# Reworked wait-value computation on the sync queue and reordered layer-norm, softmax-division and query-residue steps on the vector engine

A Trainium2 kernel in raw Bass, reviewed for correctness before it was run.

## The reference

~~~python
import numpy as np
import jax
import jax.numpy as jnp
def _softmax(x, axis=-1):
    return jax.nn.softmax(x, axis=axis)
def _gelu(x):
    return jax.nn.gelu(x, approximate=True)
def _silu(x):
    return jax.nn.silu(x)
def _sigmoid(x):
    return jax.nn.sigmoid(x)
def _layernorm(x, axis=-1, eps=1e-05):
    m = jnp.mean(x, axis=axis, keepdims=True)
    v = jnp.var(x, axis=axis, keepdims=True)
    return (x - m) / jnp.sqrt(v + eps)
def _scatter_add(tgt, idx, src, axis=0):
    return tgt.at[idx].add(src)
def _segment_sum(src, seg, n):
    return jax.ops.segment_sum(src, seg, n)
kernel_name = 'mk_xattn_seq_d1_seqx_r2_0a0028'
def setup_inputs(seed: int=0):
    np.random.seed(seed)
    _w = jnp.asarray
    def _rec_inputs():
        import jax
        import jax.numpy as jnp
        _rk = jax.random.key(seed)
        x = -0.0002928 + 1 * jax.random.normal(jax.random.fold_in(_rk, 1), (16, 512, 512), jnp.float32)
        _lenS = 512 - jax.random.randint(jax.random.fold_in(_rk, 7), (16,), 0, max(1, 512 // 4) + 1, jnp.int32)
        _lenS2 = 77 - jax.random.randint(jax.random.fold_in(_rk, 8), (16,), 0, max(1, 77 // 4) + 1, jnp.int32)
        _ctx_1024P = jax.random.normal(jax.random.fold_in(_rk, 11), (16, 16, 512), jnp.float32)
        _ctx_1024c = jax.random.dirichlet(jax.random.fold_in(_rk, 511), 0.3 * jnp.ones((16,), jnp.float32), (16, 77))
        _ctx_1024t = jnp.einsum('bsk,bkd->bsd', _ctx_1024c, _ctx_1024P)
        _ctx_1024t = _ctx_1024t * jax.lax.rsqrt(jnp.mean(jnp.square(_ctx_1024t)) + 1e-12) * 0.953939
        ctx_1024 = -1.39393e-06 + 0.999914 * (_ctx_1024t + 0.3 * jax.random.normal(jax.random.fold_in(_rk, 611), (16, 77, 512), jnp.float32))
        return (x, ctx_1024)
    x, ctx_1024 = _rec_inputs()
    def _L0_xattn_setup():
        import jax, jax.numpy as jnp
        import numpy as np
        D_MODEL = 512
        NUM_HEADS = 16
        D_K = D_MODEL // NUM_HEADS
        def _layer_norm(x, gamma, beta, eps=1e-05):
            mu = jnp.mean(x, axis=-1, keepdims=True)
            var = jnp.mean(jnp.square(x - mu), axis=-1, keepdims=True)
            return (x - mu) * jax.lax.rsqrt(var + eps) * gamma + beta
        key = jax.random.key(seed)
        ks = jax.random.split(key, 12)
        B, S = (2, 1024)
        s = 1.0 / np.sqrt(D_MODEL)
        inp = {'query': jax.random.normal(ks[0], (B, S, D_MODEL), jnp.float32), 'key': jax.random.normal(ks[1], (B, S, D_MODEL), jnp.float32), 'value': jax.random.normal(ks[2], (B, S, D_MODEL), jnp.float32), 'Wq': jax.random.normal(ks[3], (D_MODEL, D_MODEL), jnp.float32) * s, 'bq': jnp.zeros((D_MODEL,), jnp.float32), 'Wk': jax.random.normal(ks[4], (D_MODEL, D_MODEL), jnp.float32) * s, 'bk': jnp.zeros((D_MODEL,), jnp.float32), 'Wv': jax.random.normal(ks[5], (D_MODEL, D_MODEL), jnp.float32) * s, 'bv': jnp.zeros((D_MODEL,), jnp.float32), 'Wo': jax.random.normal(ks[6], (D_MODEL, D_MODEL), jnp.float32) * s, 'bo': jnp.zeros((D_MODEL,), jnp.float32), 'ln_gamma': jnp.ones((D_MODEL,), jnp.float32), 'ln_beta': jnp.zeros((D_MODEL,), jnp.float32)}
        return inp
    _L0_xattn_all = _L0_xattn_setup()
    _L0_xattn_in = {k: v for k, v in _L0_xattn_all.items() if k in ('Wq', 'bq', 'Wk', 'bk', 'Wv', 'bv', 'Wo', 'bo', 'ln_gamma', 'ln_beta')}
    del _L0_xattn_all
    return {'x': x, 'ctx_1024': ctx_1024, 'L0_xattn_Wq': _L0_xattn_in['Wq'], 'L0_xattn_bq': _L0_xattn_in['bq'], 'L0_xattn_Wk': _L0_xattn_in['Wk'], 'L0_xattn_bk': _L0_xattn_in['bk'], 'L0_xattn_Wv': _L0_xattn_in['Wv'], 'L0_xattn_bv': _L0_xattn_in['bv'], 'L0_xattn_Wo': _L0_xattn_in['Wo'], 'L0_xattn_bo': _L0_xattn_in['bo'], 'L0_xattn_ln_gamma': _L0_xattn_in['ln_gamma'], 'L0_xattn_ln_beta': _L0_xattn_in['ln_beta']}
def reference(x, ctx_1024, L0_xattn_Wq, L0_xattn_bq, L0_xattn_Wk, L0_xattn_bk, L0_xattn_Wv, L0_xattn_bv, L0_xattn_Wo, L0_xattn_bo, L0_xattn_ln_gamma, L0_xattn_ln_beta):
    import jax
    import jax.numpy as jnp
    def _L0_xattn_ref(query, key, value, Wq, bq, Wk, bk, Wv, bv, Wo, bo, ln_gamma, ln_beta):
        import jax, jax.numpy as jnp
        import numpy as np
        D_MODEL = 512
        NUM_HEADS = 16
        D_K = D_MODEL // NUM_HEADS
        def _layer_norm(x, gamma, beta, eps=1e-05):
            mu = jnp.mean(x, axis=-1, keepdims=True)
            var = jnp.mean(jnp.square(x - mu), axis=-1, keepdims=True)
            return (x - mu) * jax.lax.rsqrt(var + eps) * gamma + beta
        B, S, _ = query.shape
        def split_heads(x):
            return x.reshape(B, -1, NUM_HEADS, D_K).transpose(0, 2, 1, 3)
        Q = split_heads(query @ Wq + bq)
        K = split_heads(key @ Wk + bk)
        V = split_heads(value @ Wv + bv)
        scores = jnp.einsum('bhqd,bhkd->bhqk', Q, K) / np.sqrt(D_K).astype(np.float32)
        attn = jax.nn.softmax(scores, axis=-1)
        ctx = jnp.einsum('bhqk,bhkd->bhqd', attn, V)
        ctx = ctx.transpose(0, 2, 1, 3).reshape(B, S, D_MODEL)
        out = ctx @ Wo + bo
        return _layer_norm(out + query, ln_gamma, ln_beta)
    x = _L0_xattn_ref(x, ctx_1024, ctx_1024, L0_xattn_Wq, L0_xattn_bq, L0_xattn_Wk, L0_xattn_bk, L0_xattn_Wv, L0_xattn_bv, L0_xattn_Wo, L0_xattn_bo, L0_xattn_ln_gamma, L0_xattn_ln_beta)
    return x
_drawn_inputs = setup_inputs
def setup_inputs(seed=0):
    import zlib
    import numpy as np
    out = dict(_drawn_inputs(seed))
    spreads = {'L0_xattn_bq': (0.0, 0.397),
     'L0_xattn_bk': (0.0, 0.8),
     'L0_xattn_bv': (0.0, 0.1),
     'L0_xattn_bo': (0.0, 0.1),
     'L0_xattn_ln_gamma': (1.0, 0.2),
     'L0_xattn_ln_beta': (0.0, 0.1)}
    factors = {}
    for name, (base, spread) in spreads.items():
        noise = np.random.default_rng([zlib.crc32(name.encode()), seed]).standard_normal(out[name].shape)
        drawn = base * np.exp(spread * noise) if base else spread * noise
        out[name] = jnp.asarray(drawn.astype(out[name].dtype))
    for name, factor in factors.items():
        out[name] = (out[name] * factor).astype(out[name].dtype)
    return out
~~~

## The kernel before

This version passed the check below.

~~~python
from contextlib import ExitStack
import concourse.bass as bass
from concourse import mybir
F32 = mybir.dt.float32
F32R = mybir.dt.float32r
ALU = mybir.AluOpType
ACT = mybir.ActivationFunctionType
AX_X = mybir.AxisListType.X
P = 128
D = 512
KC = D // P
DK = 32
HC = P // DK
NCH = D // P
HALF = 2 * HC
PAIR = 2 * NCH
EPS = 1e-5
LAG_SPLIT = -4
LAG_LOAD_X = -5
LAG_ROWMAX = 1
LAG_PV = 5
LAG_SCORE = 4
LAG_OUT = 9
LAG_NORM = 10
LAG_STORE = 11
class Slot:
    def __init__(self, u, k):
        self.u, self.k = u, k
    def back(self, lag):
        return Slot(self.u, self.k - lag)
    def over(self, d, plus=0, times=1):
        return self.u * (PAIR // d * times) + (self.k // d + plus) * times
    def valid(self, n):
        return not isinstance(self.u, int) or 0 <= PAIR * self.u + self.k < n
def at_least(engine, sem, value):
    if not isinstance(value, int) or value > 0:
        engine.wait_ge(sem, value)
def project_context(nc, a, keep, kh_dram, kl_dram, v_dram, B, S2):
    NK = B * S2
    NT = 3
    cuts = [0] + [(NK * (i + 1) // NT + 1) // 2 * 2 for i in range(NT - 1)] + [NK]
    tiles_k = [(c, cuts[i], cuts[i + 1]) for c in range(KC) for i in range(NT)]
    tiles_v = [(r, min(P, NK - r)) for r in range(0, NK, P)]
    with ExitStack() as ctx:
        def sb(name, shape, dt):
            return ctx.enter_context(nc.sbuf_tensor(name, shape, dt))
        def sem(name):
            return ctx.enter_context(nc.semaphore(name))
        cx = sb("cx", [P, KC, NK], F32)
        cxh, cxl = sb("cxh", [P, KC, NK], F32R), sb("cxl", [P, KC, NK], F32R)
        w_raw = {n: sb(f"w{n}_raw", [P, KC, D], F32) for n in "kvqo"}
        wkh, wkl = sb("wkh", [P, KC, D], F32R), sb("wkl", [P, KC, D], F32R)
        wvh, wvl = sb("wvh", [P, KC, D], F32R), sb("wvl", [P, KC, D], F32R)
        kth, ktl = sb("kth", [P, 2, NK], F32R), sb("ktl", [P, 2, NK], F32R)
        vt = sb("vt", [P, 2, D], F32)
        bv_row = sb("bv_row", [P, D], F32)
        bk_col = sb("bk_col", [P, KC], F32)
        pk = [ctx.enter_context(nc.psum_tensor(f"pk{i}", [P, D], F32)) for i in range(4)]
        pv = [ctx.enter_context(nc.psum_tensor(f"pvv{i}", [P, D], F32)) for i in range(2)]
        loaded = [sem(f"loaded_{n}") for n in ("cx", "wk", "wv", "wq", "wo")]
        biases_in = sem("biases_in")
        high_ready, low_ready = sem("high_ready"), sem("low_ready")
        k_summed, k_high_out, k_low_out = sem("k_summed"), sem("k_high_out"), sem("k_low_out")
        v_summed, v_out = sem("v_summed"), sem("v_out")
        k_stored = [sem(f"k_stored{i}") for i in range(2)]
        v_stored = [sem(f"v_stored{i}") for i in range(2)]
        splits = [(cx, cxh, cxl), (w_raw["k"], wkh, wkl), (w_raw["v"], wvh, wvl),
                  (w_raw["q"], keep["wqh"], keep["wql"]), (w_raw["o"], keep["woh"], keep["wol"])]
        with nc.Block() as block:
            @block.sync
            def _(sp):
                sp.dma_start(cx[:], a["ctx_t"].rearrange("(c p) n -> p c n", p=P)).then_inc(loaded[0], 16)
                for i, n in enumerate("kvqo"):
                    sp.dma_start(w_raw[n][:], a["W" + n].rearrange("(c p) n -> p c n", p=P)).then_inc(loaded[1 + i], 16)
                    if i == 0:
                        sp.dma_start(bk_col[:], a["bk"]).then_inc(biases_in, 16)
                        sp.dma_start(bv_row[:], a["bv"].partition_broadcast(P)).then_inc(biases_in, 16)
                for c in range(KC):
                    sp.wait_ge(k_high_out, NT * (c + 1))
                    sp.wait_ge(k_low_out, NT * (c + 1))
                    for t, dst in ((kth, kh_dram), (ktl, kl_dram)):
                        sp.dma_start(dst[:, P * c:P * (c + 1), :].rearrange("b p k -> p b k"),
                                     t[:, c % 2, :].bitcast(F32).rearrange("p (b k) -> p b k", k=S2)
                                     ).then_inc(k_stored[c % 2], 16)
                for i, (r, n) in enumerate(tiles_v):
                    sp.wait_ge(v_out, i + 1)
                    sp.dma_start(v_dram[r:r + n, :], vt[0:n, i % 2, :]).then_inc(v_stored[i % 2], 16)
                for i in range(2):
                    sp.wait_ge(k_stored[i], 16 * KC)
                    sp.wait_ge(v_stored[i], 16 * ((len(tiles_v) + 1 - i) // 2))
            @block.scalar
            def _(act):
                def split_high(i):
                    act.wait_ge(loaded[i], 16)
                    for c in range(KC):
                        nc.scalar.copy(splits[i][1][:, c, :], splits[i][0][:, c, :]).then_inc(high_ready, 1)
                for i in range(2):
                    split_high(i)
                act.wait_ge(biases_in, 32)
                for i, (c, lo, hi) in enumerate(tiles_k):
                    act.wait_ge(k_summed, i + 1)
                    if c >= 2:
                        act.wait_ge(k_stored[c % 2], 32)
                    nc.scalar.activation(kth[:, c % 2, lo:hi], pk[i % 4][:, 0:hi - lo], ACT.Identity,
                                         bias=bk_col[:, c:c + 1]).then_inc(k_high_out, 1)
                    if i in (1, 3, 5):
                        split_high(2 + i // 2)
            @block.vector
            def _(dve):
                def split_low(i):
                    for c in range(KC):
                        dve.wait_ge(high_ready, KC * i + c + 1)
                        nc.vector.tensor_tensor(splits[i][2][:, c, :], splits[i][0][:, c, :],
                                                splits[i][1][:, c, :].bitcast(F32), ALU.subtract).then_inc(low_ready, 1)
                for i in range(2):
                    split_low(i)
                dve.wait_ge(biases_in, 32)
                for i, (c, lo, hi) in enumerate(tiles_k):
                    dve.wait_ge(k_high_out, i + 1)
                    if c >= 2:
                        dve.wait_ge(k_stored[c % 2], 32)
                    nc.vector.scalar_tensor_tensor(
                        out=ktl[:, c % 2, lo:hi], in0=pk[i % 4][:, 0:hi - lo], scalar=bk_col[:, c:c + 1],
                        in1=kth[:, c % 2, lo:hi].bitcast(F32), op0=ALU.add, op1=ALU.subtract).then_inc(k_low_out, 1)
                    if i in (1, 3, 5):
                        split_low(2 + i // 2)
                for i, (r, n) in enumerate(tiles_v):
                    dve.wait_ge(v_summed, i + 1)
                    if i >= 2:
                        dve.wait_ge(v_stored[i % 2], 16 * (i // 2))
                    nc.vector.tensor_tensor(vt[0:n, i % 2, :], pv[i % 2][0:n, :], bv_row[0:n, :],
                                            ALU.add).then_inc(v_out, 1)
            @block.tensor
            def _(pe):
                for i, (c, lo, hi) in enumerate(tiles_k):
                    if i >= 4:
                        pe.wait_ge(k_low_out, i - 3)
                    for kc in range(KC):
                        if i == 0:
                            pe.wait_ge(low_ready, KC + kc + 1)
                        for n, (w, x) in enumerate(((wkh, cxh), (wkh, cxl), (wkl, cxh))):
                            last = nc.tensor.matmul(pk[i % 4][:, 0:hi - lo], w[:, kc, P * c:P * (c + 1)], x[:, kc, lo:hi],
                                                    start=(kc == 0 and n == 0), stop=(kc == KC - 1 and n == 2))
                    last.then_inc(k_summed, 1)
                pe.wait_ge(low_ready, 3 * KC)
                for i, (r, m) in enumerate(tiles_v):
                    if i >= 2:
                        pe.wait_ge(v_out, i - 1)
                    for kc in range(KC):
                        for n, (x, w) in enumerate(((cxh, wvh), (cxh, wvl), (cxl, wvh))):
                            last = nc.tensor.matmul(pv[i % 2][0:m, :], x[:, kc, r:r + m], w[:, kc, :],
                                                    start=(kc == 0 and n == 0), stop=(kc == KC - 1 and n == 2))
                    last.then_inc(v_summed, 1)
def attend(nc, a, keep, kh_dram, kl_dram, v_dram, out, B, S, S2):
    NG = B * NCH
    QT = S // P
    NM = B * QT
    assert QT == NCH and B % 2 == 0
    SCALE = float(DK) ** -0.5
    QI = 3 * DK
    KR = QI + HALF
    wqh, wql, woh, wol, bq_col = (keep[n] for n in ("wqh", "wql", "woh", "wol", "bq_col"))
    xt_dram = a["x_t"].rearrange("b (c p) s -> (b c) p s", p=P)
    x_dram = a["x"].rearrange("b (t p) d -> (b t) p d", p=P)
    out_dram = out.rearrange("b (t p) d -> (b t) p d", p=P)
    with ExitStack() as ctx:
        def sb(name, shape, dt):
            return ctx.enter_context(nc.sbuf_tensor(name, shape, dt))
        def psum(name):
            return ctx.enter_context(nc.psum_tensor(name, [P, 512], F32))
        def sem(name):
            return ctx.enter_context(nc.semaphore(name))
        xt = sb("xt", [P, 2, S], F32)
        xh, xl = (sb(n, [P, 2, KC, S], F32R) for n in ("xh", "xl"))
        qh, ql = (sb(n, [P, 2, 2, S], F32R) for n in ("qh", "ql"))
        z = sb("z", [P, 2, HALF, S], F32R)
        ks = sb("ks", [P, 2, NCH * HC, S2], F32R)
        kb = sb("kb", [P, 2, NCH, HC * S2], F32R)
        vb = sb("vb", [P, 2, D], F32)
        nm = sb("nm", [P, 2, QT, HALF], F32)
        prob = sb("prob", [P, HC, S], F32)
        rden = sb("rden", [P, S], F32)
        cx = sb("cxt", [P, 2, S], F32)
        ch, cl = (sb(n, [P, 2, KC, S], F32R) for n in ("ch", "cl"))
        xn = sb("xn", [P, 2, D], F32)
        y = sb("y", [P, 4, D], F32)
        stats = sb("stats", [P, 4, 6], F32)
        mv = sb("mv", [P, 4, 2], F32)
        ve, rstd, nmr = (sb(n, [P, 4, 1], F32) for n in ("ve", "rstd", "nmr"))
        minus_half = sb("minus_half", [P, 1], F32)
        ident = sb("ident", [P, P], F32)
        ones = sb("ones", [P, DK], F32)
        gamma, beta, bo = (sb(n, [P, D], F32) for n in ("gamma_row", "beta_row", "bo_row"))
        p_q, p_a, p_t, p_v, p_d, p_o = (psum(n) for n in ("p_q", "p_a", "p_t", "p_v", "p_d", "p_o"))
        p_s = [psum(f"p_s{i}") for i in range(2)]
        xt_in = [sem(f"xt_in{i}") for i in range(2)]
        xn_in = [sem(f"xn_in{i}") for i in range(2)]
        kb_in = [sem(f"kb_in{i}") for i in range(2)]
        ksv_in = [sem(f"ksv_in{i}") for i in range(2)]
        z_in = [sem(f"z_in{i}") for i in range(2)]
        stored = [sem(f"stored{i}") for i in range(4)]
        rows_in = sem("rows_in")
        q_summed, a_summed, t_done, s_summed, pv_summed, o_summed = (
            sem(n) for n in ("q_summed", "a_summed", "t_done", "s_summed", "pv_summed", "o_summed"))
        xh_ready, qh_ready, shift_ready, prob_ready, ch_ready, normed = (
            sem(n) for n in ("xh_ready", "qh_ready", "shift_ready", "prob_ready", "ch_ready", "normed"))
        ql_ready, max_ready, rden_ready, cx_ready, y_ready, stats_ready, mv_ready, ve_ready, nmr_ready, const_dve = (
            sem(n) for n in ("ql_ready", "max_ready", "rden_ready", "cx_ready", "y_ready", "stats_ready",
                             "mv_ready", "ve_ready", "nmr_ready", "const_dve"))
        xl_ready, xb_ready, rstd_ready, scaled, y_done, cl_ready, const_pool, pool_zeroed = (
            sem(n) for n in ("xl_ready", "xb_ready", "rstd_ready", "scaled", "y_done", "cl_ready",
                             "const_pool", "pool_zeroed"))
        Z_DMAS, KB_DMAS, KSV_DMAS = 3 * HC, HC, 4
        def run(engine, slot):
            last_pair = (NG + LAG_STORE + PAIR - 1) // PAIR
            loop_from, loop_to = 2, NG // PAIR - 1
            for u in range(loop_from):
                for k in range(PAIR):
                    slot(Slot(u, k))
            with engine.Fori(loop_from, loop_to) as u:
                for k in range(PAIR):
                    slot(Slot(u, k))
            for u in range(loop_to, last_pair):
                for k in range(PAIR):
                    slot(Slot(u, k))
        block = ctx.enter_context(nc.Block())
        @block.sync
        def _(sp):
            def load_kb(b):
                i = b.k // NCH % 2
                at_least(sp, a_summed, b.over(NCH, -1, NCH * QT))
                src = kh_dram[b.over(NCH)]
                for j in range(HC):
                    sp.dma_start(kb[DK * j:DK * (j + 1), i, :, S2 * j:S2 * (j + 1)].bitcast(F32),
                                 src.rearrange("(c j d) k -> j d c k", j=HC, d=DK)[j]).then_inc(kb_in[i], 16)
            def load_ksv(b):
                i = b.k // NCH % 2
                at_least(sp, s_summed, b.over(NCH, -1, NCH * HC))
                at_least(sp, pv_summed, b.over(NCH, -1, NCH))
                for part, src in enumerate((kh_dram, kl_dram, kh_dram)):
                    sp.dma_start(ks[DK * part:DK * (part + 1), i, :, :].bitcast(F32),
                                 src[b.over(NCH)].rearrange("(h d) k -> d h k", d=DK)).then_inc(ksv_in[i], 16)
                sp.dma_start(vb[0:S2, i, :], v_dram[b.over(NCH)]).then_inc(ksv_in[i], 16)
            def load_xt(n):
                at_least(sp, xh_ready, n.over(1, -1))
                at_least(sp, xl_ready, n.over(1, -1))
                sp.dma_start(xt[:, n.k % 2, :], xt_dram[n.over(1)]).then_inc(xt_in[n.k % 2], 16)
            sp.dma_start(gamma[:], a["ln_gamma"].partition_broadcast(P)).then_inc(rows_in, 16)
            sp.dma_start(beta[:], a["ln_beta"].partition_broadcast(P)).then_inc(rows_in, 16)
            sp.dma_start(bo[:], a["bo"].partition_broadcast(P)).then_inc(rows_in, 16)
            for n in range(-LAG_LOAD_X):
                load_xt(Slot(0, n))
            sp.wait_ge(pool_zeroed, 1)
            load_kb(Slot(0, 0))
            def slot(g):
                if g.k % 2 == 0 and g.back(2).valid(NG):
                    c = g.back(2)
                    i = c.k // 2 % 2
                    sp.wait_ge(qh_ready, c.over(1, 2))
                    sp.wait_ge(ql_ready, c.over(1, 2))
                    at_least(sp, s_summed, c.over(2, -1, HALF))
                    for part, src in enumerate((qh, qh, ql)):
                        for j in range(HC):
                            sp.dma_start(z[DK * part:DK * (part + 1), i, j::HC, :].bitcast(F32),
                                         src[DK * j:DK * (j + 1), i, :, :].bitcast(F32)).then_inc(z_in[i], 16)
                if g.k % NCH == 1 and g.valid(NG):
                    load_ksv(g.back(1))
                if g.k % NCH == NCH - 1 and g.back(-1).valid(NG):
                    load_kb(g.back(-1))
                if g.back(LAG_LOAD_X).valid(NG):
                    load_xt(g.back(LAG_LOAD_X))
                m = g.back(LAG_NORM - 2)
                if m.valid(NM):
                    at_least(sp, y_ready, m.over(1, -1))
                    sp.dma_start(xn[:, m.k % 2, :], x_dram[m.over(1)]).then_inc(xn_in[m.k % 2], 16)
                m = g.back(LAG_STORE)
                if m.valid(NM):
                    sp.wait_ge(y_done, m.over(1, 1))
                    sp.dma_start(out_dram[m.over(1)], y[:, m.k % 4, :]).then_inc(stored[m.k % 4], 16)
            run(sp, slot)
            for i in range(4):
                sp.wait_ge(stored[i], 16 * (NM // 4))
        @block.tensor
        def _(pe):
            pe.wait_ge(const_pool, 2)
            pe.wait_ge(const_dve, 2)
            def project_q(g, kcs):
                i, c = g.k // NCH % 2, g.k % NCH
                if kcs[0] == 0:
                    if c == 0:
                        pe.wait_ge(xh_ready, g.over(NCH, 1, KC))
                        pe.wait_ge(xl_ready, g.over(NCH, 1, KC))
                    at_least(pe, ql_ready, g.over(1))
                for kc in kcs:
                    for n, (w, x) in enumerate(((wqh, xh), (wqh, xl), (wql, xh))):
                        last = nc.tensor.matmul(p_q[:], w[:, kc, P * c:P * (c + 1)], x[:, i, kc, :],
                                                start=(kc == 0 and n == 0), stop=(kc == KC - 1 and n == 2))
                if kcs[-1] == KC - 1:
                    last.then_inc(q_summed, 1)
            def rowmax_scores(g, t):
                if t == 0:
                    pe.wait_ge(qh_ready, g.over(1, 1))
                    if g.k % NCH == 0:
                        pe.wait_ge(kb_in[g.k // NCH % 2], g.over(PAIR, 1, 16 * KB_DMAS))
                at_least(pe, max_ready, g.over(1, 0, QT) + t)
                nc.tensor.matmul(p_a[:, 0:HC * S2], qh[:, g.k // 2 % 2, g.k % 2, P * t:P * (t + 1)],
                                 kb[:, g.k // NCH % 2, g.k % NCH, :], start=True, stop=True).then_inc(a_summed, 1)
            def turn_maxima(g):
                pe.wait_ge(max_ready, g.over(1, 2, QT))
                at_least(pe, shift_ready, g.over(2, 0, 2))
                for t in range(QT):
                    last = nc.tensor.transpose(p_t[0:HALF, P * t:P * (t + 1)], nm[:, g.k // 2 % 2, t, :], ident[:])
                last.then_inc(t_done, 1)
            def scores(g, j):
                i, s, h = g.k // 2 % 2, HC * (g.k % 2) + j, HC * (g.k % NCH) + j
                if j == 0:
                    pe.wait_ge(z_in[i], g.over(4, 1, 16 * Z_DMAS))
                    pe.wait_ge(shift_ready, g.over(1, 1))
                    if g.k % NCH == 0:
                        pe.wait_ge(ksv_in[g.k // NCH % 2], g.over(PAIR, 1, 16 * KSV_DMAS))
                at_least(pe, prob_ready, g.over(1, 0, HC) + j - 1)
                nc.tensor.matmul(p_s[j % 2][0:S2, :], ks[0:KR, g.k // NCH % 2, h, :], z[0:KR, i, s, :],
                                 start=True, stop=True).then_inc(s_summed, 1)
            def values(g):
                pe.wait_ge(prob_ready, g.over(1, 1, HC))
                at_least(pe, cx_ready, g.over(1))
                for j in range(HC):
                    h = HC * (g.k % NCH) + j
                    nc.tensor.matmul(p_v[DK * j:DK * (j + 1), :], vb[0:S2, g.k // NCH % 2, DK * h:DK * (h + 1)],
                                     prob[0:S2, j, :], start=True, stop=True)
                for j in range(HC):
                    last = nc.tensor.matmul(p_d[DK * j:DK * (j + 1), :], ones[0:S2, :], prob[0:S2, j, :],
                                            start=True, stop=True)
                last.then_inc(pv_summed, 1)
            def project_out(m, kc):
                i, t = m.k // QT % 2, m.k % QT
                if kc == 0:
                    if t == 0:
                        pe.wait_ge(ch_ready, m.over(QT, 1, KC))
                        pe.wait_ge(cl_ready, m.over(QT, 1, KC))
                    at_least(pe, y_ready, m.over(1))
                for n, (x, w) in enumerate(((ch, woh), (ch, wol), (cl, woh))):
                    last = nc.tensor.matmul(p_o[:], x[:, i, kc, P * t:P * (t + 1)], w[:, kc, :],
                                            start=(kc == 0 and n == 0), stop=(kc == KC - 1 and n == 2))
                if kc == KC - 1:
                    last.then_inc(o_summed, 1)
            def slot(g):
                q, r, s, v, o = g, g.back(LAG_ROWMAX), g.back(LAG_SCORE), g.back(LAG_PV), g.back(LAG_OUT)
                if v.valid(NG):
                    values(v)
                if g.k % 2 == 1 and g.back(3).valid(NG):
                    turn_maxima(g.back(3))
                if s.valid(NG):
                    scores(s, 0)
                    scores(s, 1)
                for half in range(2):
                    if q.valid(NG):
                        project_q(q, [2 * half, 2 * half + 1])
                    if s.valid(NG):
                        scores(s, 2 + half)
                for t in range(QT):
                    if r.valid(NG):
                        rowmax_scores(r, t)
                    if o.valid(NM):
                        project_out(o, t)
            run(pe, slot)
        @block.scalar
        def _(act):
            def exp(g, j):
                act.wait_ge(s_summed, g.over(1, 0, HC) + j + 1)
                if j == 0:
                    at_least(act, pv_summed, g.over(1))
                nc.scalar.activation(prob[0:S2, j, :], p_s[j % 2][0:S2, :], ACT.Exp, scale=SCALE).then_inc(prob_ready, 1)
            def split_x_high(n):
                i = n.k // KC % 2
                act.wait_ge(xt_in[n.k % 2], n.over(2, 1, 16))
                if n.k % KC == 0:
                    at_least(act, q_summed, n.over(KC, -1, NCH))
                nc.scalar.copy(xh[:, i, n.k % KC, :], xt[:, n.k % 2, :]).then_inc(xh_ready, 1)
            def place_maxima(g, cc):
                i = g.k // 2 % 2
                if cc == 0:
                    act.wait_ge(t_done, g.over(2, 1))
                    at_least(act, s_summed, g.over(2, -1, HALF))
                nc.scalar.copy(z[QI:KR, i, HC * cc:HC * (cc + 1), :],
                               p_t[0:HALF, :].unsqueeze(1).broadcast_to([HALF, HC, S])).then_inc(shift_ready, 1)
            def q_high(g):
                i = g.k // 2 % 2
                act.wait_ge(q_summed, g.over(1, 1))
                at_least(act, a_summed, g.over(1, -3, QT))
                if g.k % 2 == 0:
                    at_least(act, z_in[i], g.over(4, 0, 16 * Z_DMAS))
                nc.scalar.activation(qh[:, i, g.k % 2, :], p_q[:], ACT.Identity,
                                     bias=bq_col[:, g.k % NCH:g.k % NCH + 1]).then_inc(qh_ready, 1)
            def ctx_high(g):
                i = g.k // NCH % 2
                act.wait_ge(cx_ready, g.over(1, 1))
                if g.k % NCH == 0:
                    at_least(act, o_summed, g.over(NCH, -1, QT))
                nc.scalar.copy(ch[:, i, g.k % NCH, :], cx[:, g.k % 2, :]).then_inc(ch_ready, 1)
            def normalize(m):
                i = m.k % 4
                act.wait_ge(nmr_ready, m.over(1, 1))
                nc.scalar.activation(y[:, i, :], y[:, i, :], ACT.Identity, bias=nmr[:, i, :],
                                     scale=rstd[:, i, :]).then_inc(normed, 1)
            for n in range(-LAG_SPLIT):
                split_x_high(Slot(0, n))
            def slot(g):
                s, v, m, n = g.back(LAG_SCORE), g.back(LAG_PV), g.back(LAG_NORM), g.back(LAG_SPLIT)
                turn = g.k % 2 == 1 and g.back(3).valid(NG)
                if s.valid(NG):
                    exp(s, 0)
                    exp(s, 1)
                if n.valid(NG):
                    split_x_high(n)
                if turn:
                    place_maxima(g.back(3), 0)
                if s.valid(NG):
                    exp(s, 2)
                if m.valid(NM):
                    normalize(m)
                if g.valid(NG):
                    q_high(g)
                if s.valid(NG):
                    exp(s, 3)
                if turn:
                    place_maxima(g.back(3), 1)
                if v.valid(NG):
                    ctx_high(v)
            run(act, slot)
        @block.vector
        def _(dve):
            nc.vector.memset(minus_half[:], -0.5).then_inc(const_dve, 1)
            dve.wait_ge(const_pool, 2)
            for i in range(2):
                for hf in range(2):
                    last = nc.vector.tensor_copy(ks[QI:KR, i, HALF * hf:HALF * (hf + 1), :],
                                                 ident[0:HALF, 0:HALF].unsqueeze(2).broadcast_to([HALF, HALF, S2]))
            last.then_inc(const_dve, 1)
            def add_residual(m):
                i = m.k % 4
                dve.wait_ge(o_summed, m.over(1, 1))
                dve.wait_ge(xb_ready, m.over(1, 1))
                at_least(dve, stored[i], m.over(4, 0, 16))
                nc.vector.tensor_tensor(y[:, i, :], p_o[:], xn[:, m.k % 2, :], ALU.add).then_inc(y_ready, 1)
                dve.wait_ge(y_ready, m.over(1, 1))
                nc.vector.bn_stats(stats[:, i, :], y[:, i, :]).then_inc(stats_ready, 1)
                dve.wait_ge(stats_ready, m.over(1, 1))
                nc.vector.bn_aggr(mv[:, i, :], stats[:, i, :]).then_inc(mv_ready, 1)
                dve.wait_ge(mv_ready, m.over(1, 1))
                nc.vector.tensor_scalar(ve[:, i, :], mv[:, i, 1:2], EPS, None, ALU.add).then_inc(ve_ready, 1)
            def divide(g):
                i = g.k % 2
                dve.wait_ge(pv_summed, g.over(1, 1))
                nc.vector.reciprocal(rden[:], p_d[:]).then_inc(rden_ready, 1)
                dve.wait_ge(rden_ready, g.over(1, 1))
                at_least(dve, ch_ready, g.over(1, -1))
                at_least(dve, cl_ready, g.over(1, -1))
                nc.vector.tensor_tensor(cx[:, i, :], p_v[:], rden[:], ALU.mult).then_inc(cx_ready, 1)
            def mean_over_std(m):
                i = m.k % 4
                dve.wait_ge(rstd_ready, m.over(1, 1))
                nc.vector.scalar_tensor_tensor(out=nmr[:, i, :], in0=mv[:, i, 0:1], scalar=-1.0, in1=rstd[:, i, :],
                                               op0=ALU.mult, op1=ALU.mult).then_inc(nmr_ready, 1)
            def q_low(g):
                i = g.k // 2 % 2
                dve.wait_ge(qh_ready, g.over(1, 1))
                if g.k % 2 == 0:
                    at_least(dve, z_in[i], g.over(4, 0, 16 * Z_DMAS))
                nc.vector.scalar_tensor_tensor(
                    out=ql[:, i, g.k % 2, :], in0=p_q[:], scalar=bq_col[:, g.k % NCH:g.k % NCH + 1],
                    in1=qh[:, i, g.k % 2, :].bitcast(F32), op0=ALU.add, op1=ALU.subtract).then_inc(ql_ready, 1)
            def row_maxima(g, t):
                i = g.k // 2 % 2
                dve.wait_ge(a_summed, g.over(1, 0, QT) + t + 1)
                if t == 0 and g.k % 2 == 0:
                    at_least(dve, t_done, g.over(2, -1))
                nc.vector.tensor_reduce(nm[:, i, t, HC * (g.k % 2):HC * (g.k % 2 + 1)],
                                        p_a[:, 0:HC * S2].rearrange("p (h k) -> p h k", k=S2),
                                        AX_X, ALU.max, negate=True).then_inc(max_ready, 1)
            def slot(g):
                r, v, m = g.back(LAG_ROWMAX), g.back(LAG_PV), g.back(LAG_NORM)
                if m.valid(NM):
                    add_residual(m)
                if v.valid(NG):
                    divide(v)
                if m.valid(NM):
                    mean_over_std(m)
                if g.valid(NG):
                    q_low(g)
                if r.valid(NG):
                    for t in range(QT):
                        row_maxima(r, t)
            run(dve, slot)
        @block.gpsimd
        def _(pool):
            nc.gpsimd.memset(ident[:], 0.0).then_inc(const_pool, 1)
            nc.gpsimd.memset(kb[:].bitcast(F32), 0.0).then_inc(pool_zeroed, 1)
            nc.gpsimd.memset(ones[:], 1.0)
            pool.wait_ge(const_pool, 1)
            pool.wait_ge(pool_zeroed, 1)
            nc.gpsimd.affine_select(out=ident[:], in_=ident[:], compare_op=ALU.not_equal, fill=1.0, base=0,
                                    pattern=[[-1, P]], channel_multiplier=1).then_inc(const_pool, 1)
            def split_x_low(n):
                i = n.k // KC % 2
                pool.wait_ge(xh_ready, n.over(1, 1))
                nc.gpsimd.tensor_tensor(xl[:, i, n.k % KC, :], xt[:, n.k % 2, :],
                                        xh[:, i, n.k % KC, :].bitcast(F32), ALU.subtract).then_inc(xl_ready, 1)
            def inverse_std(m):
                i = m.k % 4
                pool.wait_ge(ve_ready, m.over(1, 1))
                nc.gpsimd.tensor_tensor(rstd[:, i, :], ve[:, i, :], minus_half[:], ALU.pow).then_inc(rstd_ready, 1)
            def scale_shift(m):
                i = m.k % 4
                pool.wait_ge(normed, m.over(1, 1))
                nc.gpsimd.tensor_tensor(y[:, i, :], y[:, i, :], gamma[:], ALU.mult).then_inc(scaled, 1)
                pool.wait_ge(scaled, m.over(1, 1))
                nc.gpsimd.tensor_tensor(y[:, i, :], y[:, i, :], beta[:], ALU.add).then_inc(y_done, 1)
            def ctx_low(g):
                i = g.k // NCH % 2
                pool.wait_ge(ch_ready, g.over(1, 1))
                nc.gpsimd.tensor_tensor(cl[:, i, g.k % NCH, :], cx[:, g.k % 2, :],
                                        ch[:, i, g.k % NCH, :].bitcast(F32), ALU.subtract).then_inc(cl_ready, 1)
            def add_bo(m):
                pool.wait_ge(xn_in[m.k % 2], m.over(2, 1, 16))
                nc.gpsimd.tensor_tensor(xn[:, m.k % 2, :], xn[:, m.k % 2, :], bo[:], ALU.add).then_inc(xb_ready, 1)
            pool.wait_ge(rows_in, 48)
            pool.wait_ge(const_dve, 1)
            for n in range(-LAG_SPLIT):
                split_x_low(Slot(0, n))
            def slot(g):
                v, m, n, b = g.back(LAG_PV), g.back(LAG_NORM), g.back(LAG_SPLIT), g.back(LAG_NORM - 1)
                if m.valid(NM):
                    inverse_std(m)
                if n.valid(NG):
                    split_x_low(n)
                if m.valid(NM):
                    scale_shift(m)
                if v.valid(NG):
                    ctx_low(v)
                if b.valid(NM):
                    add_bo(b)
            run(pool, slot)
def xattn(nc, a, out):
    B, S, _ = a["x"].shape
    S2 = a["ctx_t"].shape[1] // B
    kh_dram = nc.dram_tensor("k_high", (B, D, S2), F32, kind="Internal").ap()
    kl_dram = nc.dram_tensor("k_low", (B, D, S2), F32, kind="Internal").ap()
    v_dram = nc.dram_tensor("v_all", (B, S2, D), F32, kind="Internal").ap()
    with ExitStack() as ctx:
        keep = {n: ctx.enter_context(nc.sbuf_tensor(n, [P, KC, D], F32R)) for n in ("wqh", "wql", "woh", "wol")}
        keep["bq_col"] = ctx.enter_context(nc.sbuf_tensor("bq_col", [P, KC], F32))
        bq_in = ctx.enter_context(nc.semaphore("bq_in"))
        with nc.Block() as block:
            @block.sync
            def _(sp):
                sp.dma_start(keep["bq_col"][:], a["bq"]).then_inc(bq_in, 16)
                sp.wait_ge(bq_in, 16)
        project_context(nc, a, keep, kh_dram, kl_dram, v_dram.rearrange("b k d -> (b k) d"), B, S2)
        attend(nc, a, keep, kh_dram, kl_dram, v_dram, out, B, S, S2)
def kernel(**inputs):
    import numpy as np
    import concourse.bacc as bacc
    from concourse.bass_utils import run_bass_kernel_spmd
    x = np.ascontiguousarray(inputs["x"])
    context = np.asarray(inputs["ctx_1024"])
    w = {n: np.asarray(inputs[f"L0_xattn_{n}"])
         for n in ("Wq", "bq", "Wk", "bk", "Wv", "bv", "Wo", "bo", "ln_gamma", "ln_beta")}
    arrays = {"x": x, "x_t": np.ascontiguousarray(x.transpose(0, 2, 1)),
              "ctx_t": np.ascontiguousarray(context.reshape(-1, D).T)}
    for n, v in w.items():
        arrays[n] = np.ascontiguousarray(v.reshape(KC, P).T if n in ("bq", "bk") else v)
    nc = bacc.Bacc("TRN2", target_bir_lowering=False, num_devices=1)
    a = {n: nc.dram_tensor(f"in_{n}", v.shape, mybir.dt.from_np(v.dtype), kind="ExternalInput").ap()
         for n, v in arrays.items()}
    out = nc.dram_tensor("out_0_dram", x.shape, F32, kind="ExternalOutput").ap()
    xattn(nc, a, out)
    r = run_bass_kernel_spmd(nc, [{f"in_{n}": v for n, v in arrays.items()}], core_ids=[0])
    return r.results[0]["out_0_dram"]
~~~

## The change

The sync engine now computes every semaphore threshold of a group into a register before its first wait, so no address arithmetic sits between consecutive waits. On the vector engine, the layer-norm statistics and the softmax division are cut into smaller steps and interleaved: the reciprocal runs between `bn_stats` and `bn_aggr`, and the variance runs between the reciprocal and the multiply, so that the reciprocal's completion latency is covered by independent work. `mean_over_std` moves behind `q_low`, which gives GpSimd time to produce `rstd` before the vector engine asks for it. The arithmetic is unchanged.

~~~diff
--- before.py
+++ after.py
@@ -34,8 +34,12 @@
         return not isinstance(self.u, int) or 0 <= PAIR * self.u + self.k < n
 def at_least(engine, sem, value):
     if not isinstance(value, int) or value > 0:
         engine.wait_ge(sem, value)
+def all_at_least(engine, *waits):
+    values = [v if isinstance(v, int) else engine.snap(v) for _, v in waits]
+    for (sem, _), value in zip(waits, values):
+        at_least(engine, sem, value)
 def project_context(nc, a, keep, kh_dram, kl_dram, v_dram, B, S2):
     NK = B * S2
     NT = 3
     cuts = [0] + [(NK * (i + 1) // NT + 1) // 2 * 2 for i in range(NT - 1)] + [NK]
@@ -227,24 +231,22 @@
         @block.sync
         def _(sp):
             def load_kb(b):
                 i = b.k // NCH % 2
-                at_least(sp, a_summed, b.over(NCH, -1, NCH * QT))
+                all_at_least(sp, (a_summed, b.over(NCH, -1, NCH * QT)))
                 src = kh_dram[b.over(NCH)]
                 for j in range(HC):
                     sp.dma_start(kb[DK * j:DK * (j + 1), i, :, S2 * j:S2 * (j + 1)].bitcast(F32),
                                  src.rearrange("(c j d) k -> j d c k", j=HC, d=DK)[j]).then_inc(kb_in[i], 16)
             def load_ksv(b):
                 i = b.k // NCH % 2
-                at_least(sp, s_summed, b.over(NCH, -1, NCH * HC))
-                at_least(sp, pv_summed, b.over(NCH, -1, NCH))
+                all_at_least(sp, (s_summed, b.over(NCH, -1, NCH * HC)), (pv_summed, b.over(NCH, -1, NCH)))
                 for part, src in enumerate((kh_dram, kl_dram, kh_dram)):
                     sp.dma_start(ks[DK * part:DK * (part + 1), i, :, :].bitcast(F32),
                                  src[b.over(NCH)].rearrange("(h d) k -> d h k", d=DK)).then_inc(ksv_in[i], 16)
                 sp.dma_start(vb[0:S2, i, :], v_dram[b.over(NCH)]).then_inc(ksv_in[i], 16)
             def load_xt(n):
-                at_least(sp, xh_ready, n.over(1, -1))
-                at_least(sp, xl_ready, n.over(1, -1))
+                all_at_least(sp, (xh_ready, n.over(1, -1)), (xl_ready, n.over(1, -1)))
                 sp.dma_start(xt[:, n.k % 2, :], xt_dram[n.over(1)]).then_inc(xt_in[n.k % 2], 16)
             sp.dma_start(gamma[:], a["ln_gamma"].partition_broadcast(P)).then_inc(rows_in, 16)
             sp.dma_start(beta[:], a["ln_beta"].partition_broadcast(P)).then_inc(rows_in, 16)
             sp.dma_start(bo[:], a["bo"].partition_broadcast(P)).then_inc(rows_in, 16)
@@ -255,11 +257,10 @@
             def slot(g):
                 if g.k % 2 == 0 and g.back(2).valid(NG):
                     c = g.back(2)
                     i = c.k // 2 % 2
-                    sp.wait_ge(qh_ready, c.over(1, 2))
-                    sp.wait_ge(ql_ready, c.over(1, 2))
-                    at_least(sp, s_summed, c.over(2, -1, HALF))
+                    all_at_least(sp, (qh_ready, c.over(1, 2)), (ql_ready, c.over(1, 2)),
+                                 (s_summed, c.over(2, -1, HALF)))
                     for part, src in enumerate((qh, qh, ql)):
                         for j in range(HC):
                             sp.dma_start(z[DK * part:DK * (part + 1), i, j::HC, :].bitcast(F32),
                                          src[DK * j:DK * (j + 1), i, :, :].bitcast(F32)).then_inc(z_in[i], 16)
@@ -270,13 +271,13 @@
                 if g.back(LAG_LOAD_X).valid(NG):
                     load_xt(g.back(LAG_LOAD_X))
                 m = g.back(LAG_NORM - 2)
                 if m.valid(NM):
-                    at_least(sp, y_ready, m.over(1, -1))
+                    all_at_least(sp, (y_ready, m.over(1, -1)))
                     sp.dma_start(xn[:, m.k % 2, :], x_dram[m.over(1)]).then_inc(xn_in[m.k % 2], 16)
                 m = g.back(LAG_STORE)
                 if m.valid(NM):
-                    sp.wait_ge(y_done, m.over(1, 1))
+                    all_at_least(sp, (y_done, m.over(1, 1)))
                     sp.dma_start(out_dram[m.over(1)], y[:, m.k % 4, :]).then_inc(stored[m.k % 4], 16)
             run(sp, slot)
             for i in range(4):
                 sp.wait_ge(stored[i], 16 * (NM // 4))
@@ -444,16 +445,18 @@
                 at_least(dve, stored[i], m.over(4, 0, 16))
                 nc.vector.tensor_tensor(y[:, i, :], p_o[:], xn[:, m.k % 2, :], ALU.add).then_inc(y_ready, 1)
                 dve.wait_ge(y_ready, m.over(1, 1))
                 nc.vector.bn_stats(stats[:, i, :], y[:, i, :]).then_inc(stats_ready, 1)
-                dve.wait_ge(stats_ready, m.over(1, 1))
+            def invert_sums(g):
+                dve.wait_ge(pv_summed, g.over(1, 1))
+                nc.vector.reciprocal(rden[:], p_d[:]).then_inc(rden_ready, 1)
+            def variance(m):
+                i = m.k % 4
                 nc.vector.bn_aggr(mv[:, i, :], stats[:, i, :]).then_inc(mv_ready, 1)
                 dve.wait_ge(mv_ready, m.over(1, 1))
                 nc.vector.tensor_scalar(ve[:, i, :], mv[:, i, 1:2], EPS, None, ALU.add).then_inc(ve_ready, 1)
             def divide(g):
                 i = g.k % 2
-                dve.wait_ge(pv_summed, g.over(1, 1))
-                nc.vector.reciprocal(rden[:], p_d[:]).then_inc(rden_ready, 1)
                 dve.wait_ge(rden_ready, g.over(1, 1))
                 at_least(dve, ch_ready, g.over(1, -1))
                 at_least(dve, cl_ready, g.over(1, -1))
                 nc.vector.tensor_tensor(cx[:, i, :], p_v[:], rden[:], ALU.mult).then_inc(cx_ready, 1)
@@ -481,14 +484,19 @@
             def slot(g):
                 r, v, m = g.back(LAG_ROWMAX), g.back(LAG_PV), g.back(LAG_NORM)
                 if m.valid(NM):
                     add_residual(m)
+                    dve.wait_ge(stats_ready, m.over(1, 1))
+                if v.valid(NG):
+                    invert_sums(v)
+                if m.valid(NM):
+                    variance(m)
                 if v.valid(NG):
                     divide(v)
-                if m.valid(NM):
-                    mean_over_std(m)
                 if g.valid(NG):
                     q_low(g)
+                if m.valid(NM):
+                    mean_over_std(m)
                 if r.valid(NG):
                     for t in range(QT):
                         row_maxima(r, t)
             run(dve, slot)
~~~

## The check

The check is the build for the chip, then a run in the instruction-level simulator with its race detector on. The run must end, and the outputs must be finite and agree with the reference within bounds. The ways it can end:

A. it passes
B. a data race: two accesses to the same memory (SBUF, PSUM or DRAM) that nothing orders, a PSUM bank conflict among them
C. a semaphore race: a wait that different increments can meet, or an increment or clear that is not ordered with a wait and can change what the wait sees
D. deadlock or hang: instructions wait on each other for ever, whether the build finds the cycle, the simulator stops, or the run times out
E. NaN or inf turns up in an output or on the way
F. wrong values: finite, but they differ from the reference by more than the check allows
G. a read of memory that was never written or still holds another tile's data, or an access out of bounds
H. the build refuses the kernel: no space, an operand or instruction that the hardware rules do not allow, or a check of the builder such as low-precision accumulation
I. the chip stops the program with an error

## The review, before the run

**Cross-engine order around `mean_over_std` (least trusted).** The vector slot now runs `add_residual(m)`, `invert_sums(v)`, `variance(m)`, `divide(v)`, `q_low(g)`, `mean_over_std(m)`, `row_maxima`. The scalar slot is unchanged: `normalize(m)` comes before `q_high(g)`. Both engines use `m = g.back(LAG_NORM)`, that is, m = g − 10.

Take the first slot where both m and g are valid, g = 10, which is `Slot(1, 2)` in the unrolled prefix. NG = NM = 64, so both validity tests hold.

- Vector, `q_low(10)`: `dve.wait_ge(qh_ready, g.over(1, 1))` gives 8·1 + 2 + 1 = 11.
- `qh_ready` is raised only by `q_high`, once per group. After slots 0 to 9 it is 10, so the eleventh increment must come from `q_high(10)`.
- Scalar, before `q_high(10)`: `normalize(0)` does `act.wait_ge(nmr_ready, m.over(1, 1))`, with `m = Slot(1, -8)`, giving 8 − 8 + 1 = 1.
- `nmr_ready` is raised only by `mean_over_std`. Its first call, `mean_over_std(0)`, now stands after `q_low(10)` in the vector stream.

The vector engine therefore waits for `q_high(10)`, which sits behind `normalize(0)`. That waits for `mean_over_std(0)`, which sits behind the vector wait. Each stream is in order, and no other increment can reach either threshold.

In the old order `mean_over_std(0)` came first. It needed only `rstd_ready` from `inverse_std(0)`, which needs only `ve_ready`, so the chain ran forward.

Both engines do reach these points:

- `exp(6, 2)` needs `s_summed` ≥ 27. PE issues `scores(6, 2)` after the first half of `project_q(10)`, which needs only `ql_ready` ≥ 10 from slot 9.
- `place_maxima` does not run in an even slot.
- `add_residual(0)` needs `o_summed` ≥ 1, from slot 9, and `xb_ready` ≥ 1.
- GpSimd finishes `inverse_std(0)` and then stops in `scale_shift(0)` on `normed`, so it cannot break the cycle.

**Other vector hazards.**

- `stats`: `bn_aggr` follows `dve.wait_ge(stats_ready, m.over(1, 1))`, now placed in the slot before the reciprocal. Safe.
- `rden`: the multiply still waits on `rden_ready`. The next reciprocal waits on `pv_summed`, and PE's `values` first waits on `cx_ready`, so the overwrite follows the previous multiply. Safe.
- `mv`, `ve`, `nmr`, `rstd`: four slots each. Reuse after four tiles is ordered through `stored[i]` in `add_residual`. Safe.
- `p_d`, `p_v`: one bank each. PE's next writes wait on `cx_ready`, which follows both reads. Safe.
- `p_q`: `q_low` reads it after `qh_ready`, and PE reuses it after `ql_ready`. The protection is unchanged.

**Sync queue.**

- `all_at_least` evaluates the same expressions as before, so every threshold is identical. The plain `wait_ge` calls it replaces had positive thresholds.
- In the prefix and tail the values are integers, and `at_least` still skips those that are zero or negative.
- In `Fori` (u from 2 to 6) the values go through `engine.snap(v)`, at most three at a time and each used straight away. Computing a threshold early is sound because it depends only on `u`. Register pressure or `snap` refusing an expression is a small build risk.

**Counts.** `stats_ready`, `rden_ready`, `mv_ready`, `ve_ready`, `nmr_ready` and `ql_ready` still get one increment per tile or group. Totals match the waits; only the program order is unsatisfiable.

**Numerics, shapes, dtypes.** No operand or formula changed, and no buffer gains an uninitialised read.

The slots before 10 have no valid m, and the vector order there equals the old one, so nothing should fail earlier in the run.

Chances: A 2%, B 1%, C 1%, D 92%, E 0%, F 1%, G 0%, H 3%, I 0%.

Forecast: D.

## The result

The version deadlocked.

~~~text
DeadlockException: Deadlock detected!
simulate(): machine quiescent with 42 timeline(s) still parked — deadlock:
  core 0 I-1714: parked on DeviceAcquire { device: Engine { engine: PE, component: WAIT_STAGE }, role: OTHER, parts: DeviceParts { mask: 65535, mode: 0 } }
  core 0 I-1714: parked on SemWait { wait: SyncWait { sync_type: semaphore, id: 146, ant_name: Some("max_ready"), wait_mode: sem_ge_imm, wait_value: Some(37), wait_reg: None }, receive_overhead_ns: 29 }
  core 0 I-1715: parked on DeviceAcquire { device: Engine { engine: PE, component: WAIT_STAGE }, role: OTHER, parts: DeviceParts { mask: 65535, mode: 0 } }
  core 0 I-1716: parked on DeviceAcquire { device: Engine { engine: PE, component: WAIT_STAGE }, role: OTHER, parts: DeviceParts { mask: 65535, mode: 0 } }
  core 0 I-1717: parked on DeviceAcquire { device: Engine { engine: PE, component: WAIT_STAGE }, role: OTHER, parts: DeviceParts { mask: 65535, mode: 0 } }
  core 0 I-1719: parked on DeviceAcquire { device: Engine { engine: PE, component: WAIT_STAGE }, role: OTHER, parts: DeviceParts { mask: 65535, mode: 0 } }
  core 0 I-1720: parked on DeviceAcquire { device: Engine { engine: PE, component: WAIT_STAGE }, role: OTHER, parts: DeviceParts { mask: 65535, mode: 0 } }
  core 0 I-1721: parked on DeviceAcquire { device: Engine { engine: PE, component: WAIT_STAGE }, role: OTHER, parts: DeviceParts { mask: 65535, mode: 0 } }
  core 0 I-1722: parked on DeviceAcquire { device: Engine { engine: PE, component: WAIT_STAGE }, role: OTHER, parts: DeviceParts { mask: 65535, mode: 0 } }
  core 0 I-3495: parked on SemWait { wait: SyncWait { sync_type: semaphore, id: 153, ant_name: Some("nmr_ready"), wait_mode: sem_ge_imm, wait_value: Some(1), wait_reg: None }, receive_overhead_ns: 8 }
  core 0 I-3498: parked on DeviceAcquire { device: Engine { engine: Activation, component: WAIT_STAGE }, role: OTHER, parts: DeviceParts { mask: 65535, mode: 0 } }
  core 0 I-4287: parked on SemWait { wait: SyncWait { sync_type: semaphore, id: 140, ant_name: Some("qh_ready"), wait_mode: sem_ge_imm, wait_value: Some(11), wait_reg: None }, receive_overhead_ns: 11 }
  core 0 I-5245: parked on SemWait { wait: SyncWait { sync_type: semaphore, id: 144, ant_
~~~

## The repair

A later version passed the same check. Against the failing version:

~~~diff
--- before.py
+++ after.py
@@ -418,10 +418,10 @@
                     place_maxima(g.back(3), 0)
                 if s.valid(NG):
                     exp(s, 2)
-                if m.valid(NM):
-                    normalize(m)
                 if g.valid(NG):
                     q_high(g)
+                if m.valid(NM):
+                    normalize(m)
                 if s.valid(NG):
                     exp(s, 3)
                 if turn:
~~~

## Why

**The fault.** It takes two program orders, only one of which changed. The vector slot now runs:

~~~python
                if g.valid(NG):
                    q_low(g)
                if m.valid(NM):
                    mean_over_std(m)
~~~

Before the change `mean_over_std(m)` came first. The scalar slot still ran:

~~~python
                if m.valid(NM):
                    normalize(m)
                if g.valid(NG):
                    q_high(g)
~~~

Both engines use `m = g.back(LAG_NORM)`, so m = g − 10. The first slot with both valid is g = 10, `Slot(1, 2)` in the unrolled prefix.

In code order on the scalar engine, `normalize(0)` stands before `q_high(10)`. In code order on the vector engine, `q_low(10)` stands before `mean_over_std(0)`.

- `normalize(0)` waits for `nmr_ready` ≥ 8 − 8 + 1 = 1. Only `mean_over_std` raises `nmr_ready`, and its first call is the one behind `q_low(10)`.
- `q_low(10)` waits for `qh_ready` ≥ 8 + 2 + 1 = 11. Only `q_high` raises `qh_ready`, once per group. Groups 0 to 9 gave 10, and the eleventh increment is behind `normalize(0)`.

Neither instruction can start.

**The message.** I-3495 waits for `nmr_ready` at 1, and `normalize(0)` is the only wait with that value. I-4287 waits for `qh_ready` at 11. Two waits have that value: `q_low(10)` and PE's `rowmax_scores(10, 0)`. PE is parked earlier, so I-4287 is the vector wait.

PE's I-1714 waits for `max_ready` at 37. `g.over(1, 0, QT) + t` is 4·9 + 1, so this is `rowmax_scores` of group 9, t = 1, in slot 10. `max_ready` is at 36, from groups 0 to 8, because `row_maxima(9, 0)` stands behind `q_low(10)` on the vector engine. PE is a victim, not part of the cycle.

The last printed line is cut off at semaphore id 144. Ids 140, 146 and 153 match creation order for `qh_ready`, `max_ready` and `nmr_ready`. By that count 144 is `normed`, which fits GpSimd stopped in `scale_shift(0)`. This is an inference.

**The repair.** It swaps the two scalar steps, so `q_high(g)` precedes `normalize(m)`. `q_high(10)` waits for:

- `q_summed` ≥ 11, raised by PE in slot 10 before its `rowmax_scores` calls;
- `a_summed` ≥ (10 − 3)·4 = 28, already reached by group 6;
- the earlier `z` loads.

None of these depends on tile 0's norm. The chain then runs forward: `q_high(10)`, `q_low(10)`, `mean_over_std(0)`, `normalize(0)`. No wait was removed or lowered, so the repair cures the cycle and does not silence the check.

The rest of the change has nothing to do with the failure. `all_at_least`, `engine.snap`, `invert_sums`, `variance`, and the moved `stats_ready` wait all remain in the version that passed. So does the new place of `mean_over_std`, now matched by the scalar order.

Putting `mean_over_std(m)` back before `q_low(g)` would also break the cycle by the same counting (not run).

**Not settled.** Only part of the 42 parked timelines is printed, so the state of the sync queue is not shown. The failure came in the prefix, so the failing run shows nothing about the `Fori` body. By the same counting, every later slot with a valid g and a valid m holds the same cycle.

## On a chip

The same program would hang on a chip: the PSUM page of the Trainium skill calls the ScalarE and VectorE queues strict FIFO, so neither wait can be passed by the instruction that would satisfy it. The skill's hang-debugging page lists an unsatisfiable set of semaphore waits as a cause of kernel hangs, and such a run ends in a timeout. No chip run is shown.

## The review in hindsight

The review chose D and named the cycle that the simulator reported. The deciding step was to read the moved vector step against the scalar slot, which the change leaves alone: "The scalar slot is unchanged: `normalize(m)` comes before `q_high(g)`."

It then took the first slot where m and g are both valid and worked out both thresholds. Its values, `nmr_ready` 1 and `qh_ready` 11, are the ones printed in the message.

It also checked that both engines reach their waits (`exp(6, 2)`, `add_residual(0)`, `inverse_std(0)`), so that no earlier stall would come first. It foresaw that GpSimd would stop on `normed`, which fits the truncated last line.

It did not say where PE would come to rest. That would have been `rowmax_scores(9, 1)`, one step downstream of the vector wait, and the forecast did not need it. Its clearing of the sync queue and of the other vector moves is borne out, since the passing version keeps them.

## What to carry to other kernels

When a step moves within one in-order engine stream, list the semaphores it raises or awaits and those raised or awaited by the steps it passes, then read the partner engine's stream for the same slot, even if the change does not touch it. Two engines that pass results to each other in both directions must produce and consume them in compatible orders; equal totals of increments and waits do not show that. In a software pipeline, test the first slot in which all the steps of a suspected cycle are valid, since earlier slots lack one of its steps.
